# A change to a kernel

A Trainium2 kernel in Tile for eight cores. Each change is traced through the code before it is run; then its result is given, and at the end why.

## The inputs

From the reference program:

~~~python
kernel_name = 'mk_adj_resnorm_d2_adj_r2_4a912c'
~~~

The reference program's inputs, by name, type and shape, before any split over the cores:

~~~text
x: bfloat16 [5120, 64]
adj: bfloat16 [5120, 5120]
L0_gnn_W_u: bfloat16 [64, 64]
L0_gnn_diag_u: bfloat16 [2048]
L0_gnn_par_u: bfloat16 [2]
L0_gnn_W_i: bfloat16 [64, 64]
L0_gnn_diag_i: bfloat16 [3072]
L0_gnn_par_i: bfloat16 [2]
L0_gnn_ln_gamma: bfloat16 [64]
L0_gnn_ln_beta: bfloat16 [64]
L1_gnn_t: bfloat16 [1]
L1_gnn_B: bfloat16 [64, 64]
L1_gnn_W1: bfloat16 [65, 128]
L1_gnn_b1: bfloat16 [128]
L1_gnn_W2: bfloat16 [128, 64]
L1_gnn_b2: bfloat16 [64]
~~~

## The kernel

This version passes the check below.

~~~python
import concourse.bass as bass
import concourse.tile as tile
from concourse import mybir
from concourse.masks import make_identity
BF = mybir.dt.bfloat16
F32 = mybir.dt.float32
ALU = mybir.AluOpType
ACT = mybir.ActivationFunctionType
AX = mybir.AxisListType
N = 5120
D = 64
NC = 8
R = N // NC
P = 128
K = R // P
CB = R // P
T = N // P
NU = 2048
TU = NU // P
E1 = D + 1
HALF = NC // 2
GD = 3
WARM = (5, 2, 1, 1, 3)
LEAD = 10
FR = 4
LATE = 3
CHUNKS = (2,) * 19 + (1, 1)
def input_shard_spec():
    return {
        "adj": (None, ("core_a", "core_b", "hbm")),
        "x": (("core_a", "core_b", "hbm"), None),
    }
STORES = (0, 1, 3, 2, 4)
ORDER = """
h00 h01 ho00 h10 ho01 hsend0 h11 ho10 h20 ho11 hsend1 hs0 ho20 h21 sq0 tg0 r10 h30 y0 ho21 b0 hs1 hsend2 a0
ho30 h31 tg1 r20 sq1 n0 r11 h40 ho31 y1 b1 hsend3 f0 hs2 a1 fo0 h41 r21 ho40 sq2 tg2 r12 n1 hbias p0 y2 hs3
ho41 po0 f1 hbo b2 sq3 hsend4 s01 fo1 a2 r13 tg3 s02 r22 lift0 y3 s00 n2 lift1 s04 b3 drop0 p1 lift2 f2 hs4 a3
po1 fo2 s03 r23 drop1 sq4 s13 tg4 r14 n3 p2 s10 po2 y4 hid0 lift3 f3 b4 s20 drop2 s11 fo3 a4 s21 r24 p3 tanh
s12 n4 s22 po3 lift4 f4 s23 drop3 fo4 s32 p4 s30 th0 po4 s33 drop4 s40 in1 in0 in2 s42 go00 go01 s31 io0 go21
s41 gsend0 go20 s43 go10 go11 hid3 s14 go30 go31 gsend1 s24 th3 s34 gsend2 rsq gs0 s44 gsend3 b30 in3 gs1 go40
in4 a30 gs2 b31 io3 go41 a31 b32 r30 gs3 gsend4 r31 a32 n30 r32 b33 n31 xsend0 a33 n32 r33 xsend1 gs4 n33
xsend2 b34 a34 xsend3 r34 n34 xsend4
"""
ON_ACT = "ho00 ho01 po1 ho10 ho11 po2 ho30 ho31 ho41".split()
def kernel(tc, ins, outs):
    nc = tc.nc
    out = outs[0]
    x, adj = ins["x"], ins["adj"]
    groups = [list(range(NC))]
    q = tc.keep_in_program_order
    def bc(v, n):
        return v.unsqueeze(1).broadcast_to([P, n, D])
    with (
        tc.sbuf_pool(name="big", bufs=1) as big,
        tc.sbuf_pool(name="cst", bufs=1) as cst,
        tc.sbuf_pool(name="wk", bufs=1) as wk,
    ):
        ident = cst.tile([P, P], BF, name="ident")
        make_identity(nc, ident[:])
        xo = cst.tile([P, K, D], BF, name="xo")
        w_sb = cst.tile([D, 2, D], BF, name="w_sb")
        dgr = cst.tile([1, N], BF, name="dgr")
        par = cst.tile([P, 2, 2], BF, name="par")
        a_sb = big.tile([P, T, R], BF, name="a_sb")
        vecs = cst.tile([P, 3, D], BF, name="vecs")
        b_sb = cst.tile([P, P], BF, name="b_sb")
        w1 = cst.tile([P, P], BF, name="w1")
        w1b = cst.tile([2, P], BF, name="w1b")
        tb = cst.tile([2, 1], BF, name="tb")
        w2 = cst.tile([P, D], BF, name="w2")
        a_view = adj[:, :].rearrange("(t p) c -> p t c", p=P)
        first = [sum(CHUNKS[:i]) for i in range(len(CHUNKS))]
        gate = first.index(LEAD)
        def load_a(i):
            q(nc.sync.dma_start(out=a_sb[:, first[i]:first[i] + CHUNKS[i], :],
                                in_=a_view[:, first[i]:first[i] + CHUNKS[i], :]))
        q(nc.sync.dma_start(out=xo[:], in_=x[:, :].rearrange("(k p) f -> p k f", p=P)))
        load_a(0)
        q(nc.sync.dma_start(out=w_sb[:, 0, :], in_=ins["L0_gnn_W_u"][:, :]))
        q(nc.sync.dma_start(out=w_sb[:, 1, :], in_=ins["L0_gnn_W_i"][:, :]))
        q(nc.scalar.dma_start(out=par[:, 0, :], in_=ins["L0_gnn_par_u"][:].unsqueeze(0).broadcast_to([P, 2])))
        q(nc.scalar.dma_start(out=par[:, 1, :], in_=ins["L0_gnn_par_i"][:].unsqueeze(0).broadcast_to([P, 2])))
        for i in range(1, gate):
            load_a(i)
        q(nc.gpsimd.dma_start(out=dgr[:, NU:], in_=ins["L0_gnn_diag_i"][:].unsqueeze(0)))
        q(nc.gpsimd.dma_start(out=dgr[:, 0:NU], in_=ins["L0_gnn_diag_u"][:].unsqueeze(0)))
        nc.scalar.preload_act_table(ACT.Abs_reciprocal_sqrt)
        zero = cst.tile([P, 512], BF, name="zero")
        q(nc.vector.memset(zero[:], 0.0))
        q(nc.vector.memset(b_sb[:], 0.0))
        q(nc.vector.memset(w1[:], 0.0))
        q(nc.vector.memset(tb[:], 1.0))
        one = cst.tile([1, 1], BF, name="one")
        q(nc.vector.memset(one[:], 1.0))
        cpar = cst.tile([P, T], F32, name="cpar")
        q(nc.vector.memset(cpar[:], 1.0))
        eps = cst.tile([P, 1], F32, name="eps")
        q(nc.vector.memset(eps[:], 1e-5))
        e_own = cst.tile([P, K, D], BF, name="e_own")
        e_sb = cst.tile([P, NC, K * D], BF, name="e_sb")
        at = big.tile([P, CB, T, P], BF, name="at")
        z_sb = cst.tile([P, CB, E1], BF, name="z_sb")
        q(nc.vector.memset(z_sb[:, :, D:E1], 1.0))
        bT = cst.tile([P, D], BF, name="bT")
        x1 = cst.tile([P, K, P], BF, name="x1")
        q(nc.vector.memset(x1[:], 0.0))
        hb = cst.tile([P, 1], F32, name="hb")
        pid_v = nc.vector.partition_id()
        with (
            tc.psum_pool(name="pse", bufs=1) as pse,
            tc.psum_pool(name="psz", bufs=1) as psz,
            tc.psum_pool(name="pst", bufs=4) as pst,
        ):
            zp = psz.tile([P, CB, D], F32, name="zp")
            def transpose_tile(t, vector):
                pt = pst.tile([P, CB, P], BF, name="pt")
                for c in range(CB):
                    q(nc.tensor.transpose(pt[:, c, :], a_sb[:, t, c * P:(c + 1) * P], ident[:]))
                if vector:
                    q(nc.vector.tensor_copy(at[:, :, t, :], pt[:]))
                else:
                    q(nc.scalar.copy(at[:, :, t, :], pt[:]))
            def z_tile(i):
                for c in range(CB):
                    q(nc.tensor.matmul(zp[:, c, :], lhsT=a_sb[:, i, c * P:(c + 1) * P],
                                       rhs=e_sb[:, i // K, (i % K) * D:(i % K + 1) * D],
                                       start=(i == 0 and c == 0), stop=(i == T - 1), skip_group_check=True))
            pw = pse.tile([P, 512], F32, name="pw")
            pd = pse.tile([P, 512], F32, name="pd")
            idle = pd[:]
            def warm(n):
                for _ in range(n):
                    q(nc.tensor.matmul(idle, lhsT=zero[:, 0:P], rhs=zero[:], start=True, stop=True))
            warm(WARM[0])
            pid_t = nc.tensor.partition_id()
            psx = pse.tile([P, 1024], BF, name="psx")
            xT = cst.tile([D, K, P], BF, name="xT")
            for k in range(K):
                q(nc.tensor.transpose(psx[0:D, k * P:(k + 1) * P], xo[:, k, :], ident[:]))
            xs = cst.tile([P, K], F32, name="xs")
            q(nc.vector.tensor_reduce(xs[:], xo[:], axis=AX.X, op=ALU.add))
            q(nc.vector.tensor_copy(xT[:].rearrange("f k p -> f (k p)"), psx[0:D, 0:R]))
            xc = cst.tile([P, K, D], F32, name="xc")
            q(nc.vector.scalar_tensor_tensor(xc[:], xs[:].unsqueeze(2).broadcast_to([P, K, D]), -1.0 / D, xo[:],
                                             op0=ALU.mult, op1=ALU.add))
            warm(WARM[1])
            transpose_tile(0, False)
            transpose_tile(1, False)
            parf = cst.tile([P, 2, 2], F32, name="parf")
            q(nc.gpsimd.tensor_copy(parf[:], par[:]))
            for j, (lo, hi) in enumerate(((0, TU), (TU, T))):
                q(nc.gpsimd.tensor_scalar(cpar[:, lo:hi], cpar[:, lo:hi], parf[:, j, 0:1], parf[:, j, 1:2], op0=ALU.mult, op1=ALU.mult))
            ws = cst.tile([D, 2], F32, name="ws")
            q(nc.vector.tensor_reduce(ws[:], w_sb[:], axis=AX.X, op=ALU.add))
            wc = cst.tile([D, 3 * D], BF, name="wc")
            q(nc.vector.scalar_tensor_tensor(wc[:, 0:2 * D].rearrange("f (j g) -> f j g", g=D), ws[:].unsqueeze(2).broadcast_to([D, 2, D]),
                                             -1.0 / D, w_sb[:], op0=ALU.mult, op1=ALU.add))
            for k in range(K):
                side = (pid_t * K + (k + P - TU)) >> 7
                q(nc.tensor.matmul(pw[:, k * D:(k + 1) * D], lhsT=xT[:, k, :], rhs=wc[:, bass.ds(side * D, D)],
                                   start=True, stop=True))
            transpose_tile(2, False)
            warm(WARM[2])
            psd = pd[:, 0:K]
            for k in range(K):
                own = dgr[:].rearrange("o (t p) -> o t p", p=P)[:, bass.ds(pid_t * K + k, 1), :]
                q(nc.tensor.matmul(pd[:, k:k + 1], lhsT=own.rearrange("o t p -> o (t p)"), rhs=one[:], start=True, stop=True))
            dgc = cst.tile([P, K], F32, name="dgc")
            q(nc.vector.tensor_tensor(dgc[:], psd, cpar[:, bass.ds(pid_v * K, K)], op=ALU.mult))
            for k in range(K):
                q(nc.vector.scalar_tensor_tensor(e_own[:, k, :], pw[:, k * D:(k + 1) * D], dgc[:, k:k + 1], xc[:, k, :],
                                                 op0=ALU.mult, op1=ALU.add))
            q(nc.vector.tensor_copy(a_sb[:, LEAD:T, 0], e_own[:, K - 1, 0:T - LEAD]))
            with tc.collective(replica_groups=groups, shared_outs=[e_sb[:]], sems=1) as cc:
                (recv,) = cc.sems
                inc = cc.remote_dma_broadcast_einops(e_sb[:], e_own[:].rearrange("p k f -> p (k f)"), remote_sem=recv,
                                                     repeat="R p f -> S p R f")
                cc.wait_inc(recv, inc, acquire=[e_sb[:]])
            small = [(vecs[:, j, :], ins[nm][:].unsqueeze(0).broadcast_to([P, D])) for j, nm in
                     enumerate(("L0_gnn_ln_gamma", "L0_gnn_ln_beta", "L1_gnn_b2"))]
            small += [(b_sb[0:D, 0:D], ins["L1_gnn_B"][:, :]), (w1[0:D, :], ins["L1_gnn_W1"][0:D, :]), (w2[:], ins["L1_gnn_W2"][:, :])]
            for i in range(gate, len(CHUNKS)):
                load_a(i)
                if i > gate and small:
                    dst, src = small.pop(0)
                    q(nc.sync.dma_start(out=dst, in_=src))
            q(nc.gpsimd.dma_start(out=w1b[0:1, :], in_=ins["L1_gnn_W1"][D:D + 1, :]))
            q(nc.gpsimd.dma_start(out=w1b[1:2, :], in_=ins["L1_gnn_b1"][:].unsqueeze(0)))
            q(nc.gpsimd.dma_start(out=tb[0:1, :], in_=ins["L1_gnn_t"][:].unsqueeze(0)))
            res2 = wk.tile([P, K, D], F32, name="res2")
            gam = wk.tile([P, E1], F32, name="gam")
            q(nc.gpsimd.memset(gam[:, D:E1], 1.0))
            q(nc.gpsimd.tensor_copy(gam[:, 0:D], vecs[:, 0, :]))
            q(nc.gpsimd.tensor_tensor(res2[:], xo[:], bc(vecs[:, 1, :], K), op=ALU.add))
            q(nc.gpsimd.tensor_tensor(res2[:], res2[:], xo[:], op=ALU.add))
            idle = psx[:].bitcast(F32)
            done = 0
            for i in range(3, T - LATE):
                transpose_tile(i, i % 5 in (1, 2, 4))
                if i < LEAD:
                    warm(WARM[3 if i < LEAD - 1 else 4])
                if i == LEAD - 1:
                    for _ in range(LEAD):
                        z_tile(done)
                        done += 1
                elif i >= LEAD and done < i - 1:
                    z_tile(done)
                    done += 1
                if i == 32:
                    tb16 = psx[:, 0:P]
                    q(nc.tensor.transpose(tb16, b_sb[:], ident[:]))
                    q(nc.vector.tensor_copy(bT[:], tb16[:, 0:D]))
            while done < T:
                z_tile(done)
                done += 1
            q(nc.vector.tensor_copy(z_sb[:, 0:3, 0:D], zp[:, 0:3, :]))
            q(nc.scalar.copy(z_sb[:, 3:CB, 0:D], zp[:, 3:CB, :]))
            for i in range(T - LATE, T):
                transpose_tile(i, i % 2 == 0)
        hp = [wk.tile([P, NC, E1], BF, name=f"hp{k}") for k in range(K)]
        hr = [wk.tile([P, NC, E1], BF, name=f"hr{k}") for k in range(K)]
        gp = [wk.tile([P, NC, D], BF, name=f"gp{k}") for k in range(K)]
        gr = [wk.tile([P, NC, D], BF, name=f"gr{k}") for k in range(K)]
        fin = [wk.tile([P // FR, NC, FR * D], BF, name=f"fin{k}") for k in range(K)]
        x1T = wk.tile([P, K, P], BF, name="x1T")
        xb = wk.tile([P, K, D], BF, name="xb")
        hg = wk.tile([P, K, E1], F32, name="hg")
        y = wk.tile([P, K, D], F32, name="y")
        st = wk.tile([P, K, 6], F32, name="st")
        mv = wk.tile([P, 3, K, 2], F32, name="mv")
        rs = wk.tile([P, 3, K], F32, name="rs")
        sq = wk.tile([P, K, D], F32, name="sq")
        base = wk.tile([P, K, D], BF, name="base")
        x1p = wk.tile([P, K, D], F32, name="x1p")
        nb = wk.tile([P, K, D], F32, name="nb")
        hT = wk.tile([P, K, P], BF, name="hT")
        x2 = wk.tile([P, K, D], BF, name="x2")
        cc = None
        with tc.psum_pool(name="mid", bufs=1) as mid:
            bank = [mid.tile([P, 512], F32, name=f"bank{i}") for i in range(8)]
            acc = [b[:].rearrange("p (d f) -> p d f", f=D) for b in bank[0:K]]
            def half_bank(k, half):
                return (2 * k + half) % K
            def copy(name, dst, src):
                if name in ON_ACT:
                    q(nc.scalar.copy(dst, src))
                else:
                    q(nc.vector.tensor_copy(dst, src))
            def h_part(k, half):
                t = bank[half_bank(k, half)]
                for d in range(HALF):
                    for c in range(CB):
                        q(nc.tensor.matmul(t[:, d * E1:(d + 1) * E1], lhsT=at[:, c, (half * HALF + d) * K + k, :],
                                           rhs=z_sb[:, c, :], start=(c == 0), stop=(c == CB - 1)))
            def h_out(k, half):
                dst = hp[k][:, half * HALF:(half + 1) * HALF, :].rearrange("p d f -> p (d f)")
                src = bank[half_bank(k, half)][:, 0:HALF * E1]
                copy(f"ho{k}{half}", dst, src)
            def h_send(k):
                inc = cc.remote_dma_broadcast_einops(hr[k][:], hp[k][:], remote_sem=cc.sems[k],
                                                     rearrange="R P S F -> S P R F")
                cc.wait_inc(cc.sems[k], inc, acquire=[hr[k][:]])
            hs = [bank[5][:, k * E1:(k + 1) * E1] for k in range(K)]
            def h_sum(k):
                for r in range(NC):
                    q(nc.tensor.matmul(hs[k], lhsT=ident[:], rhs=hr[k][:, r, :], start=(r == 0), stop=(r == NC - 1)))
            def square(k):
                q(nc.scalar.activation(sq[:, k, :], hs[k][:, 0:D], ACT.Square, accum_out=mv[:, 0, k, 0:1]))
            def times_gamma(k):
                q(nc.vector.tensor_tensor(hg[:, k, :], hs[k], gam[:], op=ALU.mult))
            def rstd(j, k, var, scale):
                q(nc.scalar.activation(rs[:, j, k:k + 1], var, ACT.Abs_reciprocal_sqrt, bias=eps[:], scale=scale))
            def residual(k):
                q(nc.vector.scalar_tensor_tensor(y[:, k, :], hg[:, k, 0:D], rs[:, 0, k:k + 1], res2[:, k, :],
                                                 op0=ALU.mult, op1=ALU.add))
            def bn(k, src):
                q(nc.vector.bn_stats(out=st[:, k, :], in_=src))
            def bn2(j, k):
                q(nc.vector.bn_aggr(out=mv[:, j, k, :], in_=st[:, k, :]))
            def norm2(k):
                q(nc.vector.tensor_scalar(x1[:, k, 0:D], y[:, k, :], mv[:, 1, k, 0:1], rs[:, 1, k:k + 1],
                                          op0=ALU.subtract, op1=ALU.mult))
            flips = [bank[7][:, (k % 2) * D:(k % 2 + 1) * D].bitcast(BF) for k in range(K)]
            def flip(k):
                q(nc.tensor.transpose(flips[k], x1[:, k, :], ident[:]))
            def flip_out(k):
                copy(f"fo{k}", x1T[:, k, :], flips[k])
            xm = [bank[6][:, k * D:(k + 1) * D] for k in range(K)]
            def proj(k):
                q(nc.tensor.matmul(xm[k], lhsT=x1T[:, k, :], rhs=bT[:], start=True, stop=True))
            def proj_out(k):
                copy(f"po{k}", xb[:, k, :], xm[k])
            def spread(c, k):
                for d in range(NC):
                    q(nc.tensor.matmul(acc[k][:, d, :], lhsT=at[:, c, d * K + k, :], rhs=xb[:, c, :],
                                       start=(c == 0 and d == 0), stop=(c == CB - 1), skip_group_check=True))
            hid = {0: bank[5][:, 0:3 * P], 3: bank[7][:, 2 * P:4 * P]}
            def hidden(lo, hi):
                q(nc.tensor.matmul(hid[lo], lhsT=w1[:], rhs=x1T[:, lo:hi, :].rearrange("f k p -> f (k p)"),
                                   start=True, stop=True))
            def hidden_out(lo, hi):
                q(nc.scalar.activation(hT[:, lo:hi, :].rearrange("h k p -> h (k p)"), hid[lo], ACT.Tanh, bias=hb[:]))
            def hidden_bias():
                q(nc.tensor.matmul(bank[7][:, 2 * D:2 * D + 1], lhsT=w1b[:], rhs=tb[:], start=True, stop=True))
            def hidden_bias_out():
                q(nc.vector.tensor_copy(hb[:], bank[7][:, 2 * D:2 * D + 1]))
            def table(f):
                q(nc.scalar.preload_act_table(f))
            def lift(k):
                q(nc.gpsimd.tensor_tensor(x1p[:, k, :], x1[:, k, 0:D], vecs[:, 2, :], op=ALU.add))
            def drop(k):
                q(nc.vector.scalar_tensor_tensor(nb[:, k, :], xb[:, k, :], hg[:, k, D:E1], x1p[:, k, :],
                                                 op0=ALU.mult, op1=ALU.subtract))
            def intra(k):
                q(nc.tensor.matmul(xm[k], lhsT=hT[:, k, :], rhs=w2[:], start=True, stop=True))
            def intra_out(lo, hi):
                q(nc.vector.tensor_tensor(base[:, lo:hi, :].rearrange("p k f -> p (k f)"), bank[6][:, lo * D:hi * D],
                                          nb[:, lo:hi, :].rearrange("p k f -> p (k f)"), op=ALU.subtract))
            def g_out(k, half):
                if half == 0:
                    q(nc.vector.tensor_copy(gp[k][:, 0:GD, :], acc[k][:, 0:GD, :]))
                else:
                    q(nc.scalar.copy(gp[k][:, GD:, :], acc[k][:, GD:, :]))
            def g_send(k):
                inc = cc.remote_dma_broadcast_einops(
                    gr[k][:].rearrange("p r f -> p r f"), gp[k][:], remote_sem=cc.sems[k], rearrange="R P S F -> S P R F")
                cc.wait_inc(cc.sems[k], inc, acquire=[gr[k][:]])
            gs = [acc[k][:, 0, :] for k in range(K)]
            def g_sum(k):
                q(nc.tensor.matmul(gs[k], lhsT=ident[:], rhs=base[:, k, :], start=True, stop=False))
                for r in range(NC):
                    q(nc.tensor.matmul(gs[k], lhsT=ident[:], rhs=gr[k][:, r, :], start=False, stop=(r == NC - 1)))
            def norm3(k):
                q(nc.vector.tensor_scalar(x2[:, k, :], gs[k], mv[:, 2, k, 0:1], rs[:, 2, k:k + 1],
                                          op0=ALU.subtract, op1=ALU.mult))
            def x_send(k):
                inc = cc.remote_dma_broadcast_einops(fin[k][:], x2[:, k, :], remote_sem=cc.sems[K + k],
                                                     repeat="R (p i) f -> S p R (i f)", sizes={"i": FR})
                cc.wait_inc(cc.sems[K + k], inc, acquire=[fin[k][:]])
            steps = {"hbias": (hidden_bias,), "hbo": (hidden_bias_out,), "tanh": (table, ACT.Tanh), "hid0": (hidden, 0, 3),
                     "hid3": (hidden, 3, 5), "th0": (hidden_out, 0, 3), "th3": (hidden_out, 3, 5),
                     "rsq": (table, ACT.Abs_reciprocal_sqrt), "io0": (intra_out, 0, 3), "io3": (intra_out, 3, 5)}
            for k in range(K):
                steps.update({
                    f"h{k}0": (h_part, k, 0), f"h{k}1": (h_part, k, 1), f"ho{k}0": (h_out, k, 0), f"ho{k}1": (h_out, k, 1),
                    f"hsend{k}": (h_send, k), f"hs{k}": (h_sum, k), f"sq{k}": (square, k), f"tg{k}": (times_gamma, k),
                    f"r1{k}": (rstd, 0, k, mv[:, 0, k, 0:1], 1.0 / D), f"y{k}": (residual, k), f"b{k}": (bn, k, y[:, k, :]),
                    f"a{k}": (bn2, 1, k), f"r2{k}": (rstd, 1, k, mv[:, 1, k, 1:2], 1.0), f"n{k}": (norm2, k),
                    f"f{k}": (flip, k), f"fo{k}": (flip_out, k), f"p{k}": (proj, k), f"po{k}": (proj_out, k),
                    f"lift{k}": (lift, k), f"drop{k}": (drop, k), f"in{k}": (intra, k),
                    f"go{k}0": (g_out, k, 0), f"go{k}1": (g_out, k, 1), f"gsend{k}": (g_send, k), f"gs{k}": (g_sum, k),
                    f"b3{k}": (bn, k, gs[k]), f"a3{k}": (bn2, 2, k), f"r3{k}": (rstd, 2, k, mv[:, 2, k, 1:2], 1.0),
                    f"n3{k}": (norm3, k), f"xsend{k}": (x_send, k)})
                for c in range(CB):
                    steps[f"s{c}{k}"] = (spread, c, k)
            order = ORDER.split()
            assert sorted(order) == sorted(steps)
            cut = 1 + order.index(f"hsend{K - 1}")
            def run(part):
                for name in part:
                    steps[name][0](*steps[name][1:])
            with tc.collective(replica_groups=groups, shared_outs=[h[:] for h in hr], sems=K) as cc:
                run(order[:cut])
            with tc.collective(replica_groups=groups, shared_outs=[g[:] for g in gr + fin], sems=2 * K) as cc:
                run(order[cut:])
        o_view = out[:, :].rearrange("(d k p i) f -> k p d (i f)", d=NC, k=K, i=FR)
        for i, k in enumerate(STORES):
            eng = nc.sync if i % 2 == 0 else nc.scalar
            eng.dma_start(out=o_view[k], in_=fin[k][:])
~~~

## The check

Each version is built for the chip and then run in the instruction-level simulator with its race detector on. The run must end, and the outputs must be finite and agree with the reference within bounds. A version can fail by a data race, a semaphore race, a deadlock, NaN or inf, wrong values, a read of memory that it has not written, or a refusal by the build. The simulator fills memory that was never written with NaN and refuses most reads of bytes that still belong to an earlier tile. Tile gives a tile its slot at its first write; tiles of one tag take their slots in the order in which the code first writes them, while other ready work may be reordered; a deadlock over slots is found when the kernel is built.

## Change 1, to the kernel above

~~~diff
--- before.py
+++ after.py
@@ -20,7 +20,7 @@
 E1 = D + 1
 HALF = NC // 2
 GD = 3
-WARM = (5, 2, 1, 1, 3)
+WARM = (5, 1, 1, 1, 4)
 LEAD = 10
 FR = 4
 LATE = 3
@@ -58,8 +58,8 @@
         ident = cst.tile([P, P], BF, name="ident")
         make_identity(nc, ident[:])
         xo = cst.tile([P, K, D], BF, name="xo")
-        w_sb = cst.tile([D, 2, D], BF, name="w_sb")
-        dgr = cst.tile([1, N], BF, name="dgr")
+        w_sb = cst.tile([P, D], BF, name="w_sb")
+        dgr = cst.tile([T, P], BF, name="dgr")
         par = cst.tile([P, 2, 2], BF, name="par")
         a_sb = big.tile([P, T, R], BF, name="a_sb")
         vecs = cst.tile([P, 3, D], BF, name="vecs")
@@ -76,22 +76,24 @@
                                 in_=a_view[:, first[i]:first[i] + CHUNKS[i], :]))
         q(nc.sync.dma_start(out=xo[:], in_=x[:, :].rearrange("(k p) f -> p k f", p=P)))
         load_a(0)
-        q(nc.sync.dma_start(out=w_sb[:, 0, :], in_=ins["L0_gnn_W_u"][:, :]))
-        q(nc.sync.dma_start(out=w_sb[:, 1, :], in_=ins["L0_gnn_W_i"][:, :]))
-        q(nc.scalar.dma_start(out=par[:, 0, :], in_=ins["L0_gnn_par_u"][:].unsqueeze(0).broadcast_to([P, 2])))
-        q(nc.scalar.dma_start(out=par[:, 1, :], in_=ins["L0_gnn_par_i"][:].unsqueeze(0).broadcast_to([P, 2])))
+        q(nc.sync.dma_start(out=w_sb[0:D, :], in_=ins["L0_gnn_W_u"][:, :]))
+        q(nc.sync.dma_start(out=w_sb[D:P, :], in_=ins["L0_gnn_W_i"][:, :]))
+        for j, nm in enumerate(("L0_gnn_par_u", "L0_gnn_par_i")):
+            q(nc.sync.dma_start(out=par[:, j, :], in_=ins[nm][:].unsqueeze(0).broadcast_to([P, 2])))
         for i in range(1, gate):
             load_a(i)
-        q(nc.gpsimd.dma_start(out=dgr[:, NU:], in_=ins["L0_gnn_diag_i"][:].unsqueeze(0)))
-        q(nc.gpsimd.dma_start(out=dgr[:, 0:NU], in_=ins["L0_gnn_diag_u"][:].unsqueeze(0)))
+        q(nc.gpsimd.dma_start(out=dgr[TU:T, :], in_=ins["L0_gnn_diag_i"][:].rearrange("(t p) -> t p", p=P)))
+        q(nc.gpsimd.dma_start(out=dgr[0:TU, :], in_=ins["L0_gnn_diag_u"][:].rearrange("(t p) -> t p", p=P)))
         nc.scalar.preload_act_table(ACT.Abs_reciprocal_sqrt)
         zero = cst.tile([P, 512], BF, name="zero")
         q(nc.vector.memset(zero[:], 0.0))
         q(nc.vector.memset(b_sb[:], 0.0))
         q(nc.vector.memset(w1[:], 0.0))
         q(nc.vector.memset(tb[:], 1.0))
-        one = cst.tile([1, 1], BF, name="one")
-        q(nc.vector.memset(one[:], 1.0))
+        side = cst.tile([P, T], F32, name="side")
+        q(nc.vector.memset(side[:], 0.0))
+        q(nc.vector.memset(side[0:D, 0:TU], 1.0))
+        q(nc.vector.memset(side[D:P, TU:T], 1.0))
         cpar = cst.tile([P, T], F32, name="cpar")
         q(nc.vector.memset(cpar[:], 1.0))
         eps = cst.tile([P, 1], F32, name="eps")
@@ -132,41 +134,35 @@
                 for _ in range(n):
                     q(nc.tensor.matmul(idle, lhsT=zero[:, 0:P], rhs=zero[:], start=True, stop=True))
             warm(WARM[0])
-            pid_t = nc.tensor.partition_id()
             psx = pse.tile([P, 1024], BF, name="psx")
-            xT = cst.tile([D, K, P], BF, name="xT")
+            xT = cst.tile([P, K, P], BF, name="xT")
             for k in range(K):
-                q(nc.tensor.transpose(psx[0:D, k * P:(k + 1) * P], xo[:, k, :], ident[:]))
+                q(nc.tensor.transpose(psx[:, k * P:(k + 1) * P], xo[:, k, :].unsqueeze(1).broadcast_to([P, 2, D]), ident[:]))
             xs = cst.tile([P, K], F32, name="xs")
             q(nc.vector.tensor_reduce(xs[:], xo[:], axis=AX.X, op=ALU.add))
-            q(nc.vector.tensor_copy(xT[:].rearrange("f k p -> f (k p)"), psx[0:D, 0:R]))
             xc = cst.tile([P, K, D], F32, name="xc")
             q(nc.vector.scalar_tensor_tensor(xc[:], xs[:].unsqueeze(2).broadcast_to([P, K, D]), -1.0 / D, xo[:],
                                              op0=ALU.mult, op1=ALU.add))
-            warm(WARM[1])
-            transpose_tile(0, False)
-            transpose_tile(1, False)
+            q(nc.vector.tensor_tensor(xT[:], psx[:, 0:R].rearrange("f (k p) -> f k p", p=P),
+                                      side[:, bass.ds(pid_v * K, K)].unsqueeze(2).broadcast_to([P, K, P]), op=ALU.mult))
+            ws = cst.tile([P, 1], F32, name="ws")
+            q(nc.vector.tensor_reduce(ws[:], w_sb[:], axis=AX.X, op=ALU.add))
+            wc = cst.tile([P, D], BF, name="wc")
+            q(nc.vector.scalar_tensor_tensor(wc[:], ws[:].broadcast_to([P, D]), -1.0 / D, w_sb[:], op0=ALU.mult, op1=ALU.add))
             parf = cst.tile([P, 2, 2], F32, name="parf")
             q(nc.gpsimd.tensor_copy(parf[:], par[:]))
             for j, (lo, hi) in enumerate(((0, TU), (TU, T))):
                 q(nc.gpsimd.tensor_scalar(cpar[:, lo:hi], cpar[:, lo:hi], parf[:, j, 0:1], parf[:, j, 1:2], op0=ALU.mult, op1=ALU.mult))
-            ws = cst.tile([D, 2], F32, name="ws")
-            q(nc.vector.tensor_reduce(ws[:], w_sb[:], axis=AX.X, op=ALU.add))
-            wc = cst.tile([D, 3 * D], BF, name="wc")
-            q(nc.vector.scalar_tensor_tensor(wc[:, 0:2 * D].rearrange("f (j g) -> f j g", g=D), ws[:].unsqueeze(2).broadcast_to([D, 2, D]),
-                                             -1.0 / D, w_sb[:], op0=ALU.mult, op1=ALU.add))
+            warm(WARM[1])
+            transpose_tile(0, False)
+            transpose_tile(1, False)
+            psd = psx[:, R:R + T]
+            q(nc.tensor.transpose(psd, dgr[:, :], ident[0:T, 0:T]))
+            warm(WARM[2])
             for k in range(K):
-                side = (pid_t * K + (k + P - TU)) >> 7
-                q(nc.tensor.matmul(pw[:, k * D:(k + 1) * D], lhsT=xT[:, k, :], rhs=wc[:, bass.ds(side * D, D)],
-                                   start=True, stop=True))
-            transpose_tile(2, False)
-            warm(WARM[2])
-            psd = pd[:, 0:K]
-            for k in range(K):
-                own = dgr[:].rearrange("o (t p) -> o t p", p=P)[:, bass.ds(pid_t * K + k, 1), :]
-                q(nc.tensor.matmul(pd[:, k:k + 1], lhsT=own.rearrange("o t p -> o (t p)"), rhs=one[:], start=True, stop=True))
+                q(nc.tensor.matmul(pw[:, k * D:(k + 1) * D], lhsT=xT[:, k, :], rhs=wc[:], start=True, stop=True))
             dgc = cst.tile([P, K], F32, name="dgc")
-            q(nc.vector.tensor_tensor(dgc[:], psd, cpar[:, bass.ds(pid_v * K, K)], op=ALU.mult))
+            q(nc.vector.tensor_tensor(dgc[:], psd[:, bass.ds(pid_v * K, K)], cpar[:, bass.ds(pid_v * K, K)], op=ALU.mult))
             for k in range(K):
                 q(nc.vector.scalar_tensor_tensor(e_own[:, k, :], pw[:, k * D:(k + 1) * D], dgc[:, k:k + 1], xc[:, k, :],
                                                  op0=ALU.mult, op1=ALU.add))
@@ -193,11 +189,10 @@
             q(nc.gpsimd.tensor_copy(gam[:, 0:D], vecs[:, 0, :]))
             q(nc.gpsimd.tensor_tensor(res2[:], xo[:], bc(vecs[:, 1, :], K), op=ALU.add))
             q(nc.gpsimd.tensor_tensor(res2[:], res2[:], xo[:], op=ALU.add))
-            idle = psx[:].bitcast(F32)
             done = 0
-            for i in range(3, T - LATE):
+            for i in range(2, T - LATE):
                 transpose_tile(i, i % 5 in (1, 2, 4))
-                if i < LEAD:
+                if i < LEAD and i % 2:
                     warm(WARM[3 if i < LEAD - 1 else 4])
                 if i == LEAD - 1:
                     for _ in range(LEAD):
~~~

### Trace

1. Hunks in order.
 - `WARM` becomes `(5, 1, 1, 1, 4)`: only counts of filler matmuls.
 - `w_sb` goes from `[D, 2, D]` to `[P, D]`; `dgr` from `[1, N]` to `[T, P]`, that is 40 by 128.
 - The weight loads go to partition halves. The `par` loads move from the scalar queue to sync. The diagonal loads go to rows 16:40 and 0:16 of `dgr`.
 - `one` is removed; `side` `[P, T]` F32 is added with three memsets.
 - `pid_t` is removed. `xT` becomes `[P, K, P]`, the `xo` transposes give 128 rows, and the copy out of `psx` becomes a multiply by `side`. `ws` and `wc` are reshaped.
 - `psd` moves from `pd` to `psx[:, R:R + T]` and is filled by one transpose. The `pw` matmuls use one fixed `wc`. `dgc` reads `psd` at a `pid_v` offset.
 - `idle = psx[:].bitcast(F32)` goes; the loop starts at 2; the warm call runs on odd `i` only.

2. Weights. `w_sb[0:D, :]` takes rows 0..63 from `W_u` and `w_sb[D:P, :]` rows 64..127 from `W_i`. Together they write all 128 rows before `tensor_reduce(ws[:], w_sb[:])`. Each row's sum runs over 64 output columns, as the old `ws[:, j]` did. `wc[:]` is `w - sum/64` per row. Shapes are `[P, 1]` broadcast to `[P, 64]`, with `w_sb` `[P, 64]` and an output `[P, 64]`. Both SBUF inputs start at partition 0, so the differing-quadrant hazard that the Trainium skill states in its VectorE page does not arise. The reduction goes to F32.

3. Does the mask select the right half? `TU` = 2048/128 = 16. `side[0:D, 0:16]` is 1 and `side[D:P, 16:40]` is 1, the rest 0 from the full memset. Core 0 uses columns 0..4: the upper half survives, giving `W_u`. Core 3 uses 15..19: k=0 is tile 15, `W_u`; k=1..4 are tiles 16..19, `W_i`. Core 7 uses 35..39: `W_i`, and 39 is the last column. The removed expression at tile 15 was (15+112)>>7 = 0 and at tile 16 was 128>>7 = 1, the same split. The product by 1.0 or 0.0 is exact in bf16. The full memset and the two partial ones are on one engine with tracked overlaps; starts at partition 0 and 64 are ordinary.

4. The doubled transpose. The line is `transpose(psx[:, k*P:(k+1)*P], xo[:, k, :].unsqueeze(1).broadcast_to([P, 2, D]), ident[:])`. The input has 2 x 64 = 128 free elements, outer step 0, inner step 1; dim 0 is the 128 partitions. The output is `[128, 128]`: row f and row f+64 both hold feature f. That is exactly what steps 2 and 3 need, since W row 64+f must meet x feature f. Can the operand be refused? The partition dim is plain, a zero step in a later dim is an ordinary element step, and the counts match. The weight column step of 0 or 1 is small. Whether the builder demands a two-dimensional input here is not visible in the printed lines; this stays the residual doubt.

5. The transpose's output rules. The Trainium skill's PSUM page says a 2-byte transpose writes two slots as one word and is faithful for unit step, even counts and 4-byte starts. Here the starts are k*256 bytes and the counts 128. For `psd` the start is 640*2 = 1280 bytes and the count 40, even. Both satisfy it. `psx` holds 1024 bf16, and 640 + 40 = 680 fits. The clearing of has_written bits in that bank harms nothing, since nothing accumulates in `psx`.

6. The `xT` multiply. One input is PSUM bf16 `[P, 5, 128]`; the other is SBUF F32, broadcast along p. Only one tensor input comes from PSUM, and the output is SBUF bf16. It precedes the matmuls that read `xT[:, k, :]`, whose contraction is 128 against `wc` with 128 rows, giving `[128, 64]` in `pw`.

7. Diagonal. `dgr[t, p]` holds diag[t*128+p] with t 0..15 from `diag_u` (16*128 = 2048) and 16..39 from `diag_i` (24*128 = 3072). The transpose with `ident[0:T, 0:T]` is contraction 40, output `[128, 40]`. `psd[:, pid*5 : pid*5+5]` on core 7 is 35..39. Column pid*5+k, row p, equals the old `own` element. The dynamic bf16 read from PSUM has 2-byte alignment, legal for VectorE reads. `cpar` is indexed with the same offset.

8. Does anything destroy `psd` before `dgc` reads it? The earlier version let later warm matmuls overwrite all of `psx`. Now `idle` stays `pd[:]`, so every `warm` writes `pd`, and nobody reads `pd` any more. The transpose at `i == 32` writes `psx[:, 0:P]`, a disjoint range and a tracked bank. PE writing `psd` beside VectorE reading `psx[:, 0:R]` touches one bank; Tile serialises same-bank accesses of two engines within a tensor. This closes.

9. Order and deadlock. The PE queue is: five `psx` transposes, one warm, tiles 0 and 1 (copied out by ScalarE), the `psd` transpose, one warm, five `pw` matmuls. The VectorE queue is: `xs`, `xc`, `xT`, `ws`, `wc`, `dgc`, `e_own`, the column copy into `a_sb`. `dgc` needs `psd` and `cpar`. `cpar` is written on GpSimd after `parf`, which needs `par`, now on the sync queue ahead of chunks 1 to 4. No load before the gate waits on `e_own`, since `gate` is the index of tile 10, which is 5 (chunks 0..4 cover tiles 0..9). No cycle appears.

10. The loop. At i=2, 2 % 5 = 2, so VectorE copies tile 2 out, after `e_own` in its queue; tile 2 is in chunk 1, loaded before the gate. Tiles 2..9 pass through four `pt` slots drained by VectorE and ScalarE. Neither drain depends on a z matmul, which comes only at i=9 with `z_tile(0..9)`. Warm runs at 3, 5, 7 once each and at 9 four times. The middle trip i=20 has `done < 19` as before. The last, i=36, is unchanged, and every tile 0..39 is transposed once: 0, 1, 2..36, 37..39.

11. Leftover names: `pid_t`, `one` and the old three-block `wc` have no further use in the printed code. `pid_v` is defined before its first use. PSUM banks stay at 3 + 1 + 4 = 8. SBUF shrinks, since `dgr` falls from 10 KiB to 256 bytes per partition.

12. Weighing. No certain fault appears. The riskiest access is the read of `psd` in `psx`, kept intact because the line that pointed `idle` at `psx` is gone. The other exposure is a builder refusal of the zero-step three-dimensional transpose input, which the printed lines do not show. The forecast is a pass, with refusal by the build the main alternative.

Verdict before the run: it passes the check (chance of passing: 82 in 100).

### Result

The version was refused by the build.

~~~text
AssertionError: matmul: the stationary operand (lhsT) lowers to [[320, 128], [0, 2], [1, 64]], which must be a [K, M] pattern with exactly one free dimension (got 3 dims including the partition dim); slice or rearrange lhsT so its free dims merge (the compiler back end: "RHS AP can only have one free dimension")
~~~

## Trying a fix

The message refuses a stationary operand with more than one free dimension. Its pattern is the input of the `xo` transposes: 320 = 5 x 64 is the row of `xo` over 128 partitions, `[0, 2]` is the zero step added by `unsqueeze(1).broadcast_to([P, 2, D])`, and `[1, 64]` is the feature run. Steps 0 and 1 cannot merge, so changing only the view cannot help. Step 4 left this as a doubt; the new transpose line set it off. A repair that keeps one transpose per `k` can store 128 contiguous columns per `k`, holding the features twice, because `xT` must meet both halves of `w_sb`. A doubled SBUF tile supplies them and keeps one transpose per `k`. The inputs `dgr[:, :]`, `b_sb[:]` and the `a_sb` slices each have one free dimension already.

~~~diff
--- before.py
+++ after.py
@@ -137,6 +137,9 @@
             psx = pse.tile([P, 1024], BF, name="psx")
             xT = cst.tile([P, K, P], BF, name="xT")
+            xd = cst.tile([P, K, P], BF, name="xd")
+            for j in range(2):
+                q(nc.vector.tensor_copy(xd[:, :, j * D:(j + 1) * D], xo[:]))
             for k in range(K):
-                q(nc.tensor.transpose(psx[:, k * P:(k + 1) * P], xo[:, k, :].unsqueeze(1).broadcast_to([P, 2, D]), ident[:]))
+                q(nc.tensor.transpose(psx[:, k * P:(k + 1) * P], xd[:, k, :], ident[:]))
             xs = cst.tile([P, K], F32, name="xs")
             q(nc.vector.tensor_reduce(xs[:], xo[:], axis=AX.X, op=ALU.add))
~~~

`xd[:, k, :]` lowers to 128 partitions and one run of 128 elements, so the refusal goes. The two copies fill all of `xd` before TensorE reads it and wait only for the load of `xo`, so no cycle arises. `xd` costs 1280 bytes per partition, less than the reshaped `dgr` gave back. The remaining risk is a second refusal hidden so far, at the `dgr` transpose or at the dynamic reads of `psd` and `side`. Chance of passing: 86 in 100.

The patched version passed the check.

The pass confirms that 128 stored columns per `k` satisfy the builder, and that the `psd` transpose and the dynamic reads hold in the simulator; the patched version was not run on a chip. The patch cures the fault for the check. It gives up the copy-free repeat: `xd` and two VectorE copies now precede the transposes. "wait only for the load of `xo`" is false: the kept VectorE order also puts them after the memsets.

## Why change 1 failed

The deciding rule, exactly one free dimension for the stationary operand, comes from the message. The Trainium skill's tensor engine page gives a transpose as `out = in.T @ identity` and a matmul as `lhsT.T @ rhs`, which is why the data takes the stationary place and falls under that rule. Before the change the line passed `xo[:, k, :]`, one run of 64 elements, so nothing had to merge.

On a chip. The build refuses this version, so no program exists and nothing reaches a chip.

The trace in hindsight. Step 4 went wrong. It reached the right line and computed the right pattern, "outer step 0, inner step 1", but then accepted the operand because a zero step in a later dim is "an ordinary element step", which says nothing of how many free dims lhsT may have. It checked element counts and left open whether the builder wants a two-dimensional input, without working out whether the free dims fold into one. Step 12 made refusal the main alternative, so the cause was touched but not settled. Its "No certain fault appears" was false, and the `psd` read that it ranked riskiest is kept unchanged in the patched version. Its reason that `psd` is intact "because the line that pointed `idle` at `psx` is gone" was wrong too: that line and the filler matmuls that used it came after the `dgc` read in the code, so Tile would have made those writes wait for the read.

The printed code gives the arithmetic: `unsqueeze(1).broadcast_to([P, 2, D])` sets a step of 0 where merging needs 64. The remark that "The weight column step of 0 or 1 is small" treated two steps as one column step, which itself signalled the trouble.

The counts recheck: side columns, `gate` of 5, eight banks and warm calls at 3, 5, 7 and 9. The masking, diagonal and loop steps fit the later pass, which keeps those lines.

To carry over. When a change feeds a broadcast or multi-dim view to a TensorE transpose as its data, or to a matmul as lhsT, write out its steps and check that the free dims merge into one (outer step equals inner step times inner count); a zero-step repeat of a unit-step run does not.
